# Order of the GpSimd constant fills at the start of a fused layernorm and adjacency-attention kernel

A Trainium2 kernel in raw Bass, reviewed for correctness before it was run.

## The reference

~~~python
import numpy as np
import jax
import jax.numpy as jnp
def _softmax(x, axis=-1):
    return jax.nn.softmax(x, axis=axis)
def _gelu(x):
    return jax.nn.gelu(x, approximate=True)
def _silu(x):
    return jax.nn.silu(x)
def _sigmoid(x):
    return jax.nn.sigmoid(x)
def _layernorm(x, axis=-1, eps=1e-05):
    m = jnp.mean(x, axis=axis, keepdims=True)
    v = jnp.var(x, axis=axis, keepdims=True)
    return (x - m) / jnp.sqrt(v + eps)
def _scatter_add(tgt, idx, src, axis=0):
    return tgt.at[idx].add(src)
def _segment_sum(src, seg, n):
    return jax.ops.segment_sum(src, seg, n)
kernel_name = 'mk_adj_preln_d1_adj_r2_b2a7dd'
def setup_inputs(seed: int=0):
    np.random.seed(seed)
    _w = jnp.asarray
    def _rec_inputs():
        import jax
        import jax.numpy as jnp
        _gk = jax.random.key(seed)
        x = 7.22e-05 + 1 * jax.random.normal(jax.random.fold_in(_gk, 1), (4096, 512), jnp.float32)
        _a = jax.random.bernoulli(jax.random.fold_in(_gk, 2), 0.00195312, (4096, 4096))
        _a = jnp.logical_or(_a, jnp.swapaxes(_a, -1, -2))
        _a = jnp.logical_or(_a, jnp.eye(4096, dtype=bool))
        _af = _a.astype(jnp.float32)
        adj = _af
        return (x, adj)
    x, adj = _rec_inputs()
    def _L0_gnn_setup():
        import jax, jax.numpy as jnp
        import numpy as np
        N = 4096
        D = 512
        key = jax.random.key(seed)
        ks = jax.random.split(key, 13)
        w_scale = 1.0 / np.sqrt(D)
        inp = {'query': jax.random.normal(ks[0], (N, D), dtype=jnp.float32), 'key': jax.random.normal(ks[1], (N, D), dtype=jnp.float32), 'value': jax.random.normal(ks[2], (N, D), dtype=jnp.float32), 'adj_matrix': jax.random.randint(ks[3], (N, N), 0, 2).astype(jnp.float32), 'Wq': jax.random.normal(ks[4], (D, D), dtype=jnp.float32) * w_scale, 'bq': jax.random.normal(ks[5], (D,), dtype=jnp.float32) * 0.01, 'Wk': jax.random.normal(ks[6], (D, D), dtype=jnp.float32) * w_scale, 'bk': jax.random.normal(ks[7], (D,), dtype=jnp.float32) * 0.01, 'Wv': jax.random.normal(ks[8], (D, D), dtype=jnp.float32) * w_scale, 'bv': jax.random.normal(ks[9], (D,), dtype=jnp.float32) * 0.01, 'Wm': jax.random.normal(ks[10], (D, D), dtype=jnp.float32) * w_scale, 'bm': jax.random.normal(ks[11], (D,), dtype=jnp.float32) * 0.01}
        return inp
    _L0_gnn_all = _L0_gnn_setup()
    _L0_gnn_in = {k: v for k, v in _L0_gnn_all.items() if k in ('key', 'value', 'Wq', 'bq', 'Wk', 'bk', 'Wv', 'bv', 'Wm', 'bm')}
    del _L0_gnn_all
    return {'x': x, 'adj': adj, 'L0_gnn_key': _L0_gnn_in['key'], 'L0_gnn_value': _L0_gnn_in['value'], 'L0_gnn_Wq': _L0_gnn_in['Wq'], 'L0_gnn_bq': _L0_gnn_in['bq'], 'L0_gnn_Wk': _L0_gnn_in['Wk'], 'L0_gnn_bk': _L0_gnn_in['bk'], 'L0_gnn_Wv': _L0_gnn_in['Wv'], 'L0_gnn_bv': _L0_gnn_in['bv'], 'L0_gnn_Wm': _L0_gnn_in['Wm'], 'L0_gnn_bm': _L0_gnn_in['bm']}
def reference(x, adj, L0_gnn_key, L0_gnn_value, L0_gnn_Wq, L0_gnn_bq, L0_gnn_Wk, L0_gnn_bk, L0_gnn_Wv, L0_gnn_bv, L0_gnn_Wm, L0_gnn_bm):
    import jax
    import jax.numpy as jnp
    def _L0_gnn_ref(query, key, value, adj_matrix, Wq, bq, Wk, bk, Wv, bv, Wm, bm):
        import jax, jax.numpy as jnp
        import numpy as np
        N = 4096
        D = 512
        q = query @ Wq.T + bq
        k = key @ Wk.T + bk
        v = value @ Wv.T + bv
        scale = q.shape[0] ** 0.5
        scores = jnp.einsum('nd,md->nm', q, k) / scale
        adj_scores = scores * adj_matrix
        adj_scores = jnp.where(jnp.abs(adj_scores) < 1e-05, -1000000000.0, adj_scores)
        prob = jax.nn.softmax(adj_scores, axis=-1)
        x = jnp.einsum('nm,md->nd', prob, v)
        return x @ Wm.T + bm
    h = jnp.maximum(_layernorm(x, axis=-1), 0.0)
    x = x + _L0_gnn_ref(h, L0_gnn_key, L0_gnn_value, adj, L0_gnn_Wq, L0_gnn_bq, L0_gnn_Wk, L0_gnn_bk, L0_gnn_Wv, L0_gnn_bv, L0_gnn_Wm, L0_gnn_bm)
    return x
_drawn_inputs = setup_inputs
def setup_inputs(seed=0):
    import zlib
    import numpy as np
    out = dict(_drawn_inputs(seed))
    spreads = {}
    factors = {'L0_gnn_bq': 64.0, 'L0_gnn_bk': 64.0, 'L0_gnn_bv': 6.089, 'L0_gnn_bm': 5.69}
    for name, (base, spread) in spreads.items():
        noise = np.random.default_rng([zlib.crc32(name.encode()), seed]).standard_normal(out[name].shape)
        drawn = base * np.exp(spread * noise) if base else spread * noise
        out[name] = jnp.asarray(drawn.astype(out[name].dtype))
    for name, factor in factors.items():
        out[name] = (out[name] * factor).astype(out[name].dtype)
    return out
~~~

## The kernel before

This version failed with a data race:

~~~text
RaceCondition: Single-core race (core 0)
READ(eps) without proper synchronization with prior op WRITE(eps) which is Pool instruction #7, but this READ is only synchronized with Pool instructions through #5.
Prior Instruction I-358 :  PL Memset out=[dt.float32@eps_set:[[1, 128], [1, 1]]] mode=Const constant=925353388 
Current Instruction I-364 :  PL TensorTensor wait:S[stats_ready]>=1 out=[dt.float32@rstd_set:[[2, 128], [1, 1]]] in=[dt.float32@mv_set+1:[[2, 128], [1, 1]], dt.float32@eps_set:[[1, 128], [1, 1]]] op=AluOpType.add  update:S[var_ready]++1
~~~

~~~python
import concourse.bass as bass
from concourse import mybir
from contextlib import ExitStack
def adjacency_attention(nc, x, adj, key, value, Wq, bq, Wk, bk, Wv, bv, Wm, bm, out):
    fp32 = mybir.dt.float32
    fp16 = mybir.dt.float16
    i32 = mybir.dt.int32
    ALU = mybir.AluOpType
    ACT = mybir.ActivationFunctionType
    X = mybir.AxisListType.X
    ABSMAX = bass.bass_isa.ReduceOp.absmax
    P = 128
    N, D = x.shape
    M = key.shape[0]
    ND = D // P
    CW = 512
    CM = CW // P
    NC = M // CW
    NB = N // P
    STEPS = NB * NC
    PASS = 2 * NC
    NPASS = STEPS // PASS
    LAG_T = 9
    LAG_V = 10
    NPAIR = NC // 2
    ADJ_SLOTS = 4
    EPS = 1e-5
    ROOT = float(N) ** 0.5
    TOP = 8192.0
    PSCALE = 16384.0
    EXPONENT = 0x7F800000
    assert ROOT == 64.0 and NC == 8 and N % (2 * P) == 0 and M % CW == 0 and D == 4 * P
    ctx = ExitStack()
    with ctx:
        def sb(name, shape, dt=fp32):
            return ctx.enter_context(nc.sbuf_tensor(name, shape, dt))
        def sem(name):
            return ctx.enter_context(nc.semaphore(name))
        Kbuf = sb("Kbuf", [P, NC * 2048])
        Vbuf = sb("Vbuf", [P, M // P * D])
        Zbuf = sb("Zbuf", [P, 2, NC * CW])
        adjb = sb("adjb", [P, ADJ_SLOTS, CW])
        A_sb = sb("A_sb", [P, ND, D])
        B_sb = sb("B_sb", [P, ND, D])
        xq = sb("xq", [P, D])
        ho = sb("ho", [P, ND, P])
        osb = sb("osb", [P, D])
        xr = sb("xr", [P, D])
        qT = sb("qT", [P, 2, 2, ND, P], fp16)
        pT = sb("pT", [P, 2, 2, CM, P], fp16)
        drop = sb("drop", [P, CW])
        qbias = sb("qbias", [P, D])
        obias = sb("obias", [P, D])
        ident = sb("ident", [P, P])
        bqc = sb("bqc", [P, ND])
        bkc = sb("bkc", [P, ND])
        bvc = sb("bvc", [P, ND])
        wcol = sb("wcol", [P, ND + 1])
        kmax = sb("kmax", [P, NC])
        vsum = sb("vsum", [P, NC + 2])
        kst = sb("kst", [P, 7])
        vst = sb("vst", [P, 7])
        bn = sb("bn", [P, 6])
        mv = sb("mv", [P, 2])
        rstd = sb("rstd", [P, 2])
        mhalf = sb("mhalf", [P, 1])
        eps = sb("eps", [P, 1])
        qst = sb("qst", [P, 4])
        rs = sb("rs", [P, 2, 4])
        unit = sb("unit", [P, 2])
        cmx = sb("cmx", [P, 2, NC])
        smx = sb("smx", [P, 2, 3])
        psums = sb("psums", [P, 2, NPAIR])
        rsum = sb("rsum", [P, 2])
        def bank(name):
            return ctx.enter_context(nc.psum_tensor(name, [P, 512], fp32))
        S = [bank("S0"), bank("S1")]
        T = [bank("T0"), bank("T1")]
        O = [bank("O0"), bank("O1")]
        M0, M1 = bank("M0"), bank("M1")
        z0, z1 = Zbuf[:, 0, :], Zbuf[:, 1, :]
        Wq_sb = z0[:, 0:2048].rearrange("p (k d) -> p k d", k=ND)
        Wk_sb = z0[:, 2048:4096].rearrange("p (k d) -> p k d", k=ND)
        bqrep = z1[:, 0:512].rearrange("p (k n) -> p k n", k=ND)
        bvrep = z1[:, 512:1024].rearrange("p (k n) -> p k n", k=ND)
        ones = z1[:, 1024:1152]
        bmrow = z1[0:1, 1152:1664]
        VW = M // P * D - 3 * 2048
        Wv_sb = Vbuf[:, VW:VW + 2048].rearrange("p (k d) -> p k d", k=ND)
        Wm_sb = Vbuf[:, VW + 2048:VW + 4096].rearrange("p (k d) -> p k d", k=ND)
        WmT = Vbuf[:, VW + 4096:VW + 6144].rearrange("p (k d) -> p k d", k=ND)
        V_CLEAR = 4
        assert (2 + CM * V_CLEAR) * D <= VW
        START = [S[0], S[1], T[0], T[1]]
        N_WEIGHT_BANKS = 3 * ND + 3
        V_FIRST = 2
        def k_stage(g):
            at = Kbuf[:, (g + 1) * 2048:(g + 2) * 2048] if g < NC - 1 else z1[:, 2048:4096]
            return at.rearrange("p (j d) -> p j d", j=CM)
        def k_pair(g, half, s):
            at = (g * 2 + half) * ND * CW + s * CW
            return Kbuf[:, :].bitcast(fp16)[:, at:at + CW]
        V_PARTS = [(g * CM, CM) for g in range(NC - 1)] + [(M // P - 4, 2), (M // P - 2, 1), (M // P - 1, 1)]
        def v_stage(j, n=1):
            if j >= M // P - 2:
                return (xr, osb)[j - (M // P - 2)][:, :]
            return Vbuf[:, (j + 2) * D:(j + 2 + n) * D]
        def v_pair(j, half):
            at = (2 * j + half) * D
            return Vbuf[:, :].bitcast(fp16)[:, at:at + D]
        def blk(ap, s):
            return ap[:, s * P:(s + 1) * P]
        w_in = [sem(f"w_in_{n}") for n in ("qk", "v", "m")]
        b_in = sem("b_in")
        k_in = [sem(f"k_in{g}") for g in range(NC)]
        v_in = [sem(f"v_in{g}") for g in range(len(V_PARTS))]
        x_in = sem("x_in")
        x2_in = sem("x2_in")
        adj_in = [sem(f"adj_in{s}") for s in range(ADJ_SLOTS)]
        stored = sem("stored")
        ident_ready = sem("ident_ready")
        reps_ready = sem("reps_ready")
        start_mm = sem("start_mm")
        start_free = sem("start_free")
        ones_ready = sem("ones_ready")
        kmax_ready = sem("kmax_ready")
        k_small = sem("k_small")
        k_all = sem("k_all")
        k_hi = sem("k_hi")
        v_small = sem("v_small")
        v_sum = sem("v_sum")
        v_all = sem("v_all")
        v_hi = sem("v_hi")
        v_ready = sem("v_ready")
        bn_ready = sem("bn_ready")
        stats_ready = sem("stats_ready")
        var_ready = sem("var_ready")
        rstd_ready = sem("rstd_ready")
        xn_ready = sem("xn_ready")
        xT_done = sem("xT_done")
        hT_ready = sem("hT_ready")
        qp_done = sem("qp_done")
        q_small = sem("q_small")
        q_scaled = sem("q_scaled")
        qTp_done = sem("qTp_done")
        q_hi = sem("q_hi")
        q_ready = sem("q_ready")
        scores_done = sem("scores_done")
        z1_ready = sem("z1_ready")
        abs_ready = sem("abs_ready")
        drop_ready = sem("drop_ready")
        cmax_ready = sem("cmax_ready")
        rowmax_ready = sem("rowmax_ready")
        smax_ready = sem("smax_ready")
        exp_done = sem("exp_done")
        pT_done = sem("pT_done")
        p_hi = sem("p_hi")
        p_lo = sem("p_lo")
        pv_done = sem("pv_done")
        rsum_ready = sem("rsum_ready")
        osb_ready = sem("osb_ready")
        oTp_done = sem("oTp_done")
        oT_ready = sem("oT_ready")
        outp_done = sem("outp_done")
        xr_ready = sem("xr_ready")
        res_ready = sem("res_ready")
        Q_SMALL = 8
        def wait(eng, s, v):
            if not (isinstance(v, int) and v <= 0):
                eng.wait_ge(s, v)
        class Step:
            def __init__(self, i, j):
                self.t, self.j, self.c, self.p = PASS * i + j, j, j % NC, (j // NC) % 2
                self.b = 2 * i + j // NC
                fixed = isinstance(i, int)
                t, b = (self.t, self.b) if fixed else (PASS + j, 2 + j // NC)
                late = fixed and i > 0
                self.has_scores = not late or t < STEPS
                self.has_max = t >= 1 and (not late or t - 1 < STEPS)
                self.has_T = t >= LAG_T and (not late or t - LAG_T < STEPS)
                self.has_V = t >= LAG_V and (not late or t - LAG_V < STEPS)
                self.has_prep = not late or b + 1 < NB
                self.has_exp = b >= 1 and (not late or b - 1 < NB)
                self.has_out = b >= 2 and (not late or b - 2 < NB)
                self.more_adj = not late or t + ADJ_SLOTS < STEPS
                self.more_x = not late or b + 2 < NB
                self.pair = NPAIR * 2 * i + (j - LAG_T) // 2
                self.adj_n = (PASS // ADJ_SLOTS) * i + j // ADJ_SLOTS
        LAST = LAG_V + 5
        def run(engine, step):
            for j in range(PASS):
                step(Step(0, j))
            with engine.Fori(1, NPASS - 1) as i:
                for j in range(PASS):
                    step(Step(i, j))
            for j in range(PASS):
                step(Step(NPASS - 1, j))
            for j in range(LAST):
                step(Step(NPASS, j))
        block = ctx.enter_context(nc.Block())
        @block.sync
        def _(sp):
            def load_adj(b, c, slot):
                sp.dma_start(adjb[:, slot, :], adj[bass.ds(b * P, P), c * CW:(c + 1) * CW])\
                    .then_inc(adj_in[slot], 16)
            kv = key.rearrange("(g j p) d -> g p j d", p=P, j=CM)
            vv = value.rearrange("(j p) d -> p j d", p=P)
            sp.dma_start(Wq_sb, Wq.rearrange("(p k) d -> p k d", k=ND)).then_inc(w_in[0], 16)
            sp.dma_start(Wk_sb, Wk.rearrange("(p k) d -> p k d", k=ND)).then_inc(w_in[0], 16)
            sp.dma_start(xq[:, :], x[0:P, :]).then_inc(x_in, 16)
            for g in range(NC):
                sp.dma_start(k_stage(g), kv[g, :, :, :]).then_inc(k_in[g], 16)
            sp.dma_start(Wv_sb, Wv.rearrange("(p k) d -> p k d", k=ND)).then_inc(w_in[1], 16)
            sp.dma_start(Wm_sb, Wm.rearrange("(k p) d -> p k d", p=P)).then_inc(w_in[2], 16)
            for t in range(ADJ_SLOTS):
                load_adj(0, t, t)
            for g, (j, m) in enumerate(V_PARTS):
                if g == V_CLEAR:
                    sp.wait_ge(start_mm, N_WEIGHT_BANKS)
                sp.dma_start(v_stage(j, m).rearrange("p (j d) -> p j d", j=m), vv[:, j:j + m, :])\
                    .then_inc(v_in[g], 16)
            sp.wait_ge(qTp_done, 1)
            sp.dma_start(xq[:, :], x[P:2 * P, :]).then_inc(x_in, 16)
            def step(s):
                if s.has_scores and s.more_adj:
                    wait(sp, z1_ready, s.t + 1)
                    load_adj(s.b + (s.c + ADJ_SLOTS) // NC, (s.c + ADJ_SLOTS) % NC, s.j % ADJ_SLOTS)
                if s.c == 0 and s.has_out:
                    o = s.b - 2
                    wait(sp, stored, 16 * o)
                    sp.dma_start(xr[:, :], x[bass.ds(o * P, P), :]).then_inc(x2_in, 16)
                if s.c == 6 and s.more_x:
                    wait(sp, qTp_done, s.b + 2)
                    sp.dma_start(xq[:, :], x[bass.ds((s.b + 2) * P, P), :]).then_inc(x_in, 16)
                if s.c == 7 and s.has_out:
                    o = s.b - 2
                    wait(sp, res_ready, o + 1)
                    sp.dma_start(out[bass.ds(o * P, P), :], xr[:, :]).then_inc(stored, 16)
            run(sp, step)
            sp.wait_ge(res_ready, NB)
            sp.dma_start(out[(NB - 1) * P:NB * P, :], xr[:, :]).then_inc(stored, 16)
            sp.wait_ge(stored, 16 * NB)
        @block.gpsimd
        def _(pool):
            pool.memset(ident[:, :], 0.0).then_inc(ident_ready, 1)
            pool.memset(mhalf[:, :], -0.5)
            pool.memset(eps[:, :], EPS)
            pool.wait_ge(ident_ready, 1)
            pool.affine_select(out=ident[:, :], in_=ident[:, :], compare_op=ALU.not_equal, fill=1.0,
                               base=0, pattern=[[-1, P]], channel_multiplier=1).then_inc(ident_ready, 1)
            def rstd_of(n):
                wait(pool, stats_ready, n)
                nc.gpsimd.tensor_tensor(rstd[:, 0:1], mv[:, 1:2], eps[:, :], ALU.add).then_inc(var_ready, 1)
                wait(pool, var_ready, n)
                nc.gpsimd.tensor_tensor(rstd[:, 1:2], rstd[:, 0:1], mhalf[:, :], ALU.pow).then_inc(rstd_ready, 1)
            rstd_of(1)
            pool.wait_ge(k_small, 1)
            nc.gpsimd.partition_all_reduce(kst[:, 1:2], kst[:, 0:1], P, ABSMAX).then_inc(k_all, 1)
            pool.wait_ge(v_small, 1)
            nc.gpsimd.partition_all_reduce(vst[:, 1:2], vst[:, 0:1], P, ABSMAX).then_inc(v_all, 1)
            def step(s):
                if s.c == 0 and s.has_prep:
                    rstd_of(s.b + 2)
                if s.c == 2 and s.has_out:
                    wait(pool, x2_in, 16 * (s.b - 1))
                    nc.gpsimd.tensor_tensor(xr[:, :], xr[:, :], obias[:, :], ALU.add).then_inc(xr_ready, 1)
            run(pool, step)
        @block.tensor
        def _(pe):
            def split_product(ps, lhs, rhs, start, stop):
                nc.tensor.matmul(ps, lhs[0], rhs[0], start=start, stop=False)
                nc.tensor.matmul(ps, lhs[0], rhs[1], start=False, stop=False)
                return nc.tensor.matmul(ps, lhs[1], rhs[0], start=False, stop=stop)
            def transpose_x(n):
                wait(pe, xn_ready, n)
                wait(pe, q_ready, n - 1)
                for s in range(ND):
                    last = nc.tensor.transpose(blk(M0, s), blk(xq, s), ident[:, :])
                last.then_inc(xT_done, 1)
            def project_q(n, out_before):
                wait(pe, hT_ready, n)
                for s in range(ND):
                    nc.tensor.matmul(M0[:, 0:1], ho[:, s, :], wcol[:, s:s + 1], start=(s == 0), stop=(s == ND - 1))
                wait(pe, res_ready, out_before)
                for s in range(ND):
                    last = nc.tensor.matmul(M1[:, :], ho[:, s, :], A_sb[:, s, :], start=(s == 0), stop=(s == ND - 1))
                last.then_inc(qp_done, 1)
            def transpose_q(n):
                wait(pe, q_scaled, n)
                for s in range(ND):
                    last = nc.tensor.transpose(blk(M0, s), blk(xq, s), ident[:, :])
                last.then_inc(qTp_done, 1)
            def free(n):
                wait(pe, start_free, n - 3)
            pe.wait_ge(w_in[0], 32)
            n = 0
            for s in range(ND):
                free(n)
                for k in range(ND):
                    last = nc.tensor.matmul(START[n % 4][:, :], Wq_sb[:, k, s * P:(s + 1) * P], Wk_sb[:, k, :],
                                            start=(k == 0), stop=(k == ND - 1))
                last.then_inc(start_mm, 1)
                n += 1
            free(n)
            pe.wait_ge(reps_ready, 1)
            for k in range(ND):
                last = nc.tensor.matmul(START[n % 4][:, :], bqrep[:, k, :], Wk_sb[:, k, :], start=(k == 0), stop=(k == ND - 1))
            last.then_inc(start_mm, 1)
            n += 1
            free(n)
            for s in range(ND + 1):
                for k in range(ND):
                    lhs = Wq_sb[:, k, s * P:(s + 1) * P] if s < ND else bqrep[:, k, :]
                    last = nc.tensor.matmul(START[n % 4][:, s:s + 1], lhs, bkc[:, k:k + 1], start=(k == 0), stop=(k == ND - 1))
            last.then_inc(start_mm, 1)
            n += 1
            pe.wait_ge(ident_ready, 2)
            transpose_x(1)
            pe.wait_ge(start_free, ND + 2)
            project_q(1, 0)
            pe.wait_ge(w_in[2], 16)
            wmv = Wm_sb.rearrange("f s (e k) -> f s k e", k=ND)
            for k in range(ND):
                free(n)
                for s in range(ND):
                    last = nc.tensor.transpose(blk(START[n % 4], s), wmv[:, s, k, :], ident[:, :])
                last.then_inc(start_mm, 1)
                n += 1
            pe.wait_ge(w_in[1], 16)
            for s in range(ND):
                free(n)
                if s == 0:
                    pe.wait_ge(start_free, n)
                for k in range(ND):
                    last = nc.tensor.matmul(START[n % 4][:, :], Wv_sb[:, k, s * P:(s + 1) * P], WmT[:, k, :],
                                            start=(k == 0), stop=(k == ND - 1))
                last.then_inc(start_mm, 1)
                n += 1
            free(n)
            for k in range(ND):
                nc.tensor.matmul(START[n % 4][:, :], bvrep[:, k, :], WmT[:, k, :], start=(k == 0), stop=False)
            nc.tensor.matmul(START[n % 4][:, :], ones[0:1, :], bmrow, start=False, stop=True).then_inc(start_mm, 1)
            n += 1
            assert n == N_WEIGHT_BANKS
            for g in range(NC):
                pe.wait_ge(k_in[g], 16)
                for s in range(ND):
                    free(n)
                    for m in range(CM):
                        last = nc.tensor.transpose(blk(START[n % 4], m), k_stage(g)[:, m, s * P:(s + 1) * P], ident[:, :])
                    last.then_inc(start_mm, 1)
                    n += 1
            transpose_q(1)
            pe.wait_ge(start_free, n)
            def step(s):
                if s.has_scores:
                    if s.c == 0:
                        wait(pe, q_ready, s.b + 1)
                    wait(pe, z1_ready, s.t - 1)
                    for f in range(ND):
                        last = split_product(S[s.j % 2][:, :], [qT[:, s.p, h, f, :] for h in range(2)],
                                             [k_pair(s.c, h, f) for h in range(2)], f == 0, f == ND - 1)
                    last.then_inc(scores_done, 1)
                if s.has_T:
                    ju = s.j - LAG_T
                    if ju % 2 == 0:
                        wait(pe, exp_done, s.pair + 1)
                    wait(pe, p_lo, s.t - LAG_T - 1)
                    probs = Zbuf[:, (ju // NC) % 2, (ju % NC) * CW:(ju % NC + 1) * CW]
                    for m in range(CM):
                        last = nc.tensor.transpose(blk(T[ju % 2], m), blk(probs, m), ident[:, :])
                    last.then_inc(pT_done, 1)
                if s.has_V:
                    jw = s.j - LAG_V
                    wait(pe, p_lo, s.t - LAG_V + 1)
                    if jw % NC == 0:
                        wait(pe, osb_ready, s.b - 2)
                    if isinstance(s.t, int) and s.t < PASS:
                        wait(pe, v_ready, (jw + 1) * CM if s.t < PASS - 1 else M // P)
                    for m in range(CM):
                        tile = (jw % NC) * CM + m
                        last = split_product(O[(jw // NC) % 2][:, :], [pT[:, jw % 2, h, m, :] for h in range(2)],
                                             [v_pair(tile, h) for h in range(2)],
                                             jw % NC == 0 and m == 0, jw % NC == NC - 1 and m == CM - 1)
                    last.then_inc(pv_done, 1)
                if s.c == 2 and s.has_prep:
                    transpose_x(s.b + 2)
                if s.c == 3 and s.has_prep:
                    project_q(s.b + 2, s.b - 2)
                if s.c == 4 and s.has_out:
                    o = s.b - 2
                    wait(pe, osb_ready, o + 1)
                    if s.has_prep:
                        wait(pe, q_small, Q_SMALL * (s.b + 1) + 1)
                    wait(pe, res_ready, o)
                    for f in range(ND):
                        last = nc.tensor.transpose(blk(M1, f), blk(osb, f), ident[:, :])
                    last.then_inc(oTp_done, 1)
                if s.c == 5 and s.has_prep:
                    transpose_q(s.b + 2)
                if s.c == 6 and s.has_out:
                    wait(pe, oT_ready, s.b - 1)
                    for f in range(ND):
                        last = nc.tensor.matmul(M1[:, :], ho[:, f, :], B_sb[:, f, :], start=(f == 0), stop=(f == ND - 1))
                    last.then_inc(outp_done, 1)
            run(pe, step)
        @block.scalar
        def _(act):
            act.dma_start(bqc[:, :], bq.rearrange("(p k) -> p k", k=ND)).then_inc(b_in, 16)
            act.dma_start(bkc[:, :], bk.rearrange("(p k) -> p k", k=ND)).then_inc(b_in, 16)
            act.dma_start(bvc[:, :], bv.rearrange("(p k) -> p k", k=ND)).then_inc(b_in, 16)
            act.dma_start(bmrow, bm.rearrange("(a n) -> a n", a=1)).then_inc(b_in, 16)
            def h_T(n, out_before):
                wait(act, xT_done, n)
                wait(act, outp_done, out_before)
                nc.scalar.activation(ho[:, :, :].rearrange("p s n -> p (s n)"), M0[:, :], ACT.Relu).then_inc(hT_ready, 1)
            def q_high(n, p):
                wait(act, qTp_done, n)
                nc.scalar.activation(qT[:, p, 0, :, :].rearrange("p s n -> p (s n)"), M0[:, :], ACT.Copy).then_inc(q_hi, 1)
            n = 0
            def out_of(dst, width=512, scale=1.0):
                nonlocal n
                act.wait_ge(start_mm, n + 1)
                nc.scalar.activation(dst, START[n % 4][:, 0:width], ACT.Copy, scale=scale).then_inc(start_free, 1)
                n += 1
            for s in range(ND):
                out_of(A_sb[:, s, :])
            out_of(qbias[:, :])
            out_of(wcol[:, :], ND + 1, 1.0 / ROOT)
            h_T(1, 0)
            for k in range(ND):
                out_of(WmT[:, k, :])
            for s in range(ND):
                out_of(B_sb[:, s, :])
            out_of(obias[:, :])
            act.wait_ge(k_small, 5)
            for g in range(NC):
                for s in range(ND):
                    act.wait_ge(start_mm, n + 1)
                    nc.scalar.activation(k_pair(g, 0, s), START[n % 4][:, :], ACT.Copy,
                                         scale=kst[:, 4:5]).then_inc(k_hi, 1)
                    n += 1
            q_high(1, 0)
            for g, (j, m) in enumerate(V_PARTS):
                act.wait_ge(v_in[g], 16)
                if g > 0:
                    act.wait_ge(v_sum, g)
                scrap = pT[:, :, :, :, :].rearrange("p a b m n -> p (a b m n)")[:, 0:m * D]
                nc.scalar.activation(scrap, v_stage(j, m), ACT.Abs, scale=2.0 ** -14,
                                     accum_out=vsum[:, g:g + 1]).then_inc(v_sum, 1)
            def value_high(j):
                if j == 0:
                    act.wait_ge(v_small, 5)
                if j >= 2:
                    act.wait_ge(v_ready, j - 1)
                nc.scalar.activation(v_pair(j, 0), v_stage(j), ACT.Copy, scale=vst[:, 4:5]).then_inc(v_hi, 1)
            def step(s):
                if s.has_T:
                    ju = s.j - LAG_T
                    wait(act, pT_done, s.t - LAG_T + 1)
                    wait(act, pv_done, s.t - LAG_T - 1)
                    nc.scalar.activation(pT[:, ju % 2, 0, :, :].rearrange("p m n -> p (m n)"), T[ju % 2][:, :],
                                         ACT.Copy, scale=PSCALE).then_inc(p_hi, 1)
                if s.has_scores:
                    wait(act, z1_ready, s.t + 1)
                    wait(act, cmax_ready, s.t)
                    nc.scalar.activation(drop[:, :], Zbuf[:, s.p, s.c * CW:(s.c + 1) * CW], ACT.Abs).then_inc(abs_ready, 1)
                if s.c % 2 == 0 and s.has_exp:
                    k, pp = s.c // 2, 1 - s.p
                    if k == 0:
                        wait(act, smax_ready, 2 * s.b)
                    at = Zbuf[:, pp, 2 * k * CW:2 * (k + 1) * CW]
                    nc.scalar.activation(at, at, ACT.Exp, bias=smx[:, pp, 1:2], scale=smx[:, pp, 2:3],
                                         accum_out=psums[:, pp, k:k + 1]).then_inc(exp_done, 1)
                if isinstance(s.t, int) and V_FIRST <= s.t < V_FIRST + NC:
                    for j in range((s.t - V_FIRST) * CM, (s.t - V_FIRST + 1) * CM):
                        value_high(j)
                if s.c == 2 and s.has_prep:
                    h_T(s.b + 2, s.b - 2)
                if s.c == 4 and s.has_out:
                    wait(act, oTp_done, s.b - 1)
                    if s.has_prep:
                        wait(act, qp_done, s.b + 2)
                    nc.scalar.activation(ho[:, :, :].rearrange("p s n -> p (s n)"), M1[:, :], ACT.Copy).then_inc(oT_ready, 1)
                if s.c == 5 and s.has_prep:
                    q_high(s.b + 2, 1 - s.p)
            run(act, step)
        @block.vector
        def _(dve):
            def row_stats(n):
                wait(dve, x_in, 16 * n)
                nc.vector.bn_stats(bn[:, :], xq[:, :]).then_inc(bn_ready, 1)
            def mean_var():
                nc.vector.bn_aggr(mv[:, :], bn[:, :]).then_inc(stats_ready, 1)
            def normalise(n):
                wait(dve, rstd_ready, n)
                nc.vector.tensor_scalar(xq[:, :], xq[:, :], mv[:, 0:1], rstd[:, 1:2], ALU.subtract, ALU.mult)\
                    .then_inc(xn_ready, 1)
            def row_scales(n, p):
                first = Q_SMALL * (n - 1)
                wait(dve, qp_done, n)
                nc.vector.tensor_tensor(xq[:, :], M1[:, :], qbias[:, :], ALU.add).then_inc(q_small, 1)
                wait(dve, q_small, first + 1)
                nc.vector.tensor_reduce(qst[:, 0:1], xq[:, :], X, ALU.max, apply_absolute_value=True).then_inc(q_small, 1)
                wait(dve, q_small, first + 2)
                nc.vector.tensor_scalar_max(qst[:, 1:2], qst[:, 0:1], 2.0 ** -20).then_inc(q_small, 1)
                wait(dve, q_small, first + 3)
                nc.vector.tensor_scalar(qst[:, 2:3].bitcast(i32), qst[:, 1:2].bitcast(i32), EXPONENT, None,
                                        ALU.bitwise_and).then_inc(q_small, 1)
                wait(dve, q_small, first + 4)
                nc.vector.reciprocal(qst[:, 3:4], qst[:, 2:3]).then_inc(q_small, 1)
                nc.vector.tensor_scalar(unit[:, p:p + 1], qst[:, 2:3], kunit, None, ALU.mult).then_inc(q_small, 1)
                wait(dve, q_small, first + 5)
                nc.vector.tensor_scalar(rs[:, p, 0:1], qst[:, 3:4], kper, None, ALU.mult).then_inc(q_small, 1)
                wait(dve, q_small, first + 7)
                nc.vector.tensor_scalar(rs[:, p, 3:4], M0[:, 0:1], wcol[:, ND:ND + 1], rs[:, p, 0:1], ALU.add, ALU.mult)
                nc.vector.tensor_scalar(rs[:, p, 1:2], rs[:, p, 0:1], 1e-5, None, ALU.mult)
                nc.vector.tensor_scalar(rs[:, p, 2:3], rs[:, p, 0:1], -1e9, None, ALU.mult).then_inc(q_small, 1)
                nc.vector.tensor_scalar(xq[:, :], xq[:, :], qst[:, 3:4], TOP, ALU.mult, ALU.mult).then_inc(q_scaled, 1)
            def q_low(n, p):
                wait(dve, q_hi, n)
                nc.vector.tensor_tensor(qT[:, p, 1, :, :].rearrange("p s n -> p (s n)"), M0[:, :],
                                        qT[:, p, 0, :, :].rearrange("p s n -> p (s n)"), ALU.subtract).then_inc(q_ready, 1)
            kscale, kunit, kper = kst[:, 4:5], kst[:, 5:6], kst[:, 6:7]
            vscale, vunit = vst[:, 4:5], vst[:, 5:6]
            dve.wait_ge(b_in, 64)
            nc.vector.memset(ones, 1.0).then_inc(ones_ready, 1)
            dve.wait_ge(ones_ready, 1)
            for k in range(ND):
                nc.vector.tensor_scalar(bqrep[:, k, :], ones, bqc[:, k:k + 1], None, ALU.mult)
                last = nc.vector.tensor_scalar(bvrep[:, k, :], ones, bvc[:, k:k + 1], None, ALU.mult)
            last.then_inc(reps_ready, 1)
            row_stats(1)
            dve.wait_ge(bn_ready, 1)
            mean_var()
            normalise(1)
            def scale_of(st, chain, reduced, least, top, unit_of):
                dve.wait_ge(reduced, 1)
                nc.vector.tensor_scalar_max(st[:, 0:1], st[:, 1:2], least).then_inc(chain, 1)
                dve.wait_ge(chain, 2)
                nc.vector.tensor_scalar(st[:, 2:3].bitcast(i32), st[:, 0:1].bitcast(i32), EXPONENT, None,
                                        ALU.bitwise_and).then_inc(chain, 1)
                dve.wait_ge(chain, 3)
                nc.vector.reciprocal(st[:, 3:4], st[:, 2:3]).then_inc(chain, 1)
                nc.vector.tensor_scalar(st[:, 5:6], st[:, 2:3], unit_of, None, ALU.mult)
                dve.wait_ge(chain, 4)
                nc.vector.tensor_scalar(st[:, 4:5], st[:, 3:4], top, None, ALU.mult)
                nc.vector.tensor_scalar(st[:, 6:7], st[:, 3:4], 1.0 / unit_of, None, ALU.mult).then_inc(chain, 1)
            for g in range(NC):
                dve.wait_ge(k_in[g], 16)
                last = nc.vector.tensor_reduce(kmax[:, g:g + 1], k_stage(g).rearrange("p j d -> p (j d)"), X, ALU.max,
                                               apply_absolute_value=True)
            last.then_inc(kmax_ready, 1)
            dve.wait_ge(kmax_ready, 1)
            nc.vector.tensor_reduce(kst[:, 0:1], kmax[:, :], X, ALU.max).then_inc(k_small, 1)
            scale_of(kst, k_small, k_all, 2.0 ** -40, TOP, 1.0 / (TOP * TOP * ROOT))
            dve.wait_ge(k_small, 5)
            row_scales(1, 0)
            n = N_WEIGHT_BANKS
            for g in range(NC):
                for s in range(ND):
                    dve.wait_ge(k_hi, g * ND + s + 1)
                    nc.vector.scalar_tensor_tensor(out=k_pair(g, 1, s), in0=START[n % 4][:, :], scalar=kscale,
                                                   in1=k_pair(g, 0, s), op0=ALU.mult, op1=ALU.subtract)\
                        .then_inc(start_free, 1)
                    n += 1
            q_low(1, 0)
            def value_low(j):
                dve.wait_ge(v_hi, j + 1)
                nc.vector.scalar_tensor_tensor(out=v_pair(j, 1), in0=v_stage(j), scalar=vscale,
                                               in1=v_pair(j, 0), op0=ALU.mult, op1=ALU.subtract).then_inc(v_ready, 1)
            def step(s):
                r = s.p
                z = Zbuf[:, r, s.c * CW:(s.c + 1) * CW]
                if s.c == 0 and s.has_prep:
                    row_stats(s.b + 2)
                if s.has_scores:
                    if s.c == 0:
                        wait(dve, q_small, Q_SMALL * (s.b + 1))
                        if s.has_prep:
                            wait(dve, bn_ready, s.b + 2)
                    wait(dve, scores_done, s.t + 1)
                    wait(dve, adj_in[s.j % ADJ_SLOTS], 16 * (s.adj_n + 1))
                    wait(dve, pT_done, s.t - PASS + 1)
                    wait(dve, drop_ready, s.t)
                    nc.vector.scalar_tensor_tensor(out=z, in0=S[s.j % 2][:, :], scalar=rs[:, r, 3:4],
                                                   in1=adjb[:, s.j % ADJ_SLOTS, :], op0=ALU.add, op1=ALU.mult)\
                        .then_inc(z1_ready, 1)
                if s.c == 0 and s.has_prep:
                    mean_var()
                if s.has_max:
                    if not s.has_scores:
                        wait(dve, drop_ready, s.t)
                    q, c = (s.j - 1) // NC % 2, (s.j - 1) % NC
                    last = Zbuf[:, q, c * CW:(c + 1) * CW]
                    nc.vector.tensor_tensor_reduce(out=last, in0=drop[:, :], in1=last, scale=1.0, scalar=-3.4e38,
                                                   op0=ALU.add, op1=ALU.max, accum_out=cmx[:, q, c:c + 1])\
                        .then_inc(cmax_ready, 1)
                    if s.c == 0:
                        wait(dve, cmax_ready, s.t)
                        nc.vector.tensor_reduce(smx[:, q, 0:1], cmx[:, q, :], X, ALU.max).then_inc(rowmax_ready, 1)
                        wait(dve, exp_done, NPAIR * (s.b - 2))
                        nc.vector.tensor_copy(smx[:, q, 2:3], unit[:, q:q + 1]).then_inc(smax_ready, 1)
                        wait(dve, rowmax_ready, s.b)
                        nc.vector.tensor_scalar(smx[:, q, 1:2], smx[:, q, 0:1], unit[:, q:q + 1], -1.0,
                                                ALU.mult, ALU.mult).then_inc(smax_ready, 1)
                if s.has_T:
                    ju = s.j - LAG_T
                    wait(dve, p_hi, s.t - LAG_T + 1)
                    nc.vector.scalar_tensor_tensor(out=pT[:, ju % 2, 1, :, :].rearrange("p m n -> p (m n)"),
                                                   in0=T[ju % 2][:, :], scalar=PSCALE,
                                                   in1=pT[:, ju % 2, 0, :, :].rearrange("p m n -> p (m n)"),
                                                   op0=ALU.mult, op1=ALU.subtract).then_inc(p_lo, 1)
                if s.has_scores:
                    wait(dve, abs_ready, s.t + 1)
                    nc.vector.tensor_scalar(drop[:, :], drop[:, :], rs[:, r, 1:2], rs[:, r, 2:3], ALU.is_lt, ALU.mult)\
                        .then_inc(drop_ready, 1)
                if isinstance(s.t, int):
                    if s.t == V_FIRST - 1:
                        dve.wait_ge(v_sum, len(V_PARTS))
                        nc.vector.tensor_reduce(vst[:, 0:1], vsum[:, :], X, ALU.add).then_inc(v_small, 1)
                        scale_of(vst, v_small, v_all, 2.0 ** -40, 1.0, 1.0 / PSCALE)
                    if V_FIRST <= s.t < V_FIRST + NC:
                        for j in range((s.t - V_FIRST) * CM, (s.t - V_FIRST + 1) * CM):
                            value_low(j)
                if s.c == 1 and s.has_prep:
                    normalise(s.b + 2)
                if s.c == 1 and s.has_out:
                    o, q = s.b - 2, s.p
                    wait(dve, exp_done, NPAIR * (o + 1))
                    nc.vector.tensor_reduce(rsum[:, 0:1], psums[:, q, :], X, ALU.add).then_inc(rsum_ready, 1)
                    wait(dve, rsum_ready, 2 * o + 1)
                    nc.vector.reciprocal(rsum[:, 1:2], rsum[:, 0:1]).then_inc(rsum_ready, 1)
                    wait(dve, rsum_ready, 2 * o + 2)
                    wait(dve, pv_done, NC * (o + 1))
                    wait(dve, oTp_done, o)
                    nc.vector.tensor_scalar(osb[:, :], O[q][:, :], rsum[:, 1:2], vunit, ALU.mult, ALU.mult)\
                        .then_inc(osb_ready, 1)
                if s.c == 3 and s.has_prep:
                    row_scales(s.b + 2, 1 - s.p)
                if s.c == 5 and s.has_prep:
                    q_low(s.b + 2, 1 - s.p)
                if s.c == 6 and s.has_out:
                    wait(dve, outp_done, s.b - 1)
                    wait(dve, xr_ready, s.b - 1)
                    nc.vector.tensor_tensor(xr[:, :], M1[:, :], xr[:, :], ALU.add).then_inc(res_ready, 1)
            run(dve, step)
_INS = ["x", "adj", "L0_gnn_key", "L0_gnn_value", "L0_gnn_Wq", "L0_gnn_bq", "L0_gnn_Wk", "L0_gnn_bk",
        "L0_gnn_Wv", "L0_gnn_bv", "L0_gnn_Wm", "L0_gnn_bm"]
_OUTS = [((4096, 512), "float32")]
def kernel(**inputs):
    import numpy as _np
    import concourse.bacc as _bacc
    from concourse import mybir as _mybir
    from concourse.bass_utils import run_bass_kernel_spmd as _run
    nc = _bacc.Bacc("TRN2", target_bir_lowering=False, num_devices=1)
    arrays, args = {}, []
    for name in _INS:
        a = _np.ascontiguousarray(inputs[name])
        arrays[f"in_{name}_dram"] = a
        args.append(nc.dram_tensor(f"in_{name}_dram", a.shape, _mybir.dt.from_np(a.dtype), kind="ExternalInput").ap())
    for i, (shape, dtype) in enumerate(_OUTS):
        dt = _mybir.dt.from_np(_np.dtype(dtype))
        args.append(nc.dram_tensor(f"out_{i}_dram", shape, dt, kind="ExternalOutput").ap())
    adjacency_attention(nc, *args)
    r = _run(nc, [arrays], core_ids=[0])
    return r.results[0]["out_0_dram"]
~~~

## The change

The GpSimd engine fills three constants before the pipeline starts: the transpose identity, the exponent -0.5 and the layernorm epsilon. The change issues the two small fills first and the identity fill last. The existing wait on `ident_ready` then covers all three, so the layernorm `add` and `pow` on GpSimd read settled constants without a new semaphore.

~~~diff
--- before.py
+++ after.py
@@ -241,11 +241,11 @@
             sp.dma_start(out[(NB - 1) * P:NB * P, :], xr[:, :]).then_inc(stored, 16)
             sp.wait_ge(stored, 16 * NB)
         @block.gpsimd
         def _(pool):
-            pool.memset(ident[:, :], 0.0).then_inc(ident_ready, 1)
             pool.memset(mhalf[:, :], -0.5)
             pool.memset(eps[:, :], EPS)
+            pool.memset(ident[:, :], 0.0).then_inc(ident_ready, 1)
             pool.wait_ge(ident_ready, 1)
             pool.affine_select(out=ident[:, :], in_=ident[:, :], compare_op=ALU.not_equal, fill=1.0,
                                base=0, pattern=[[-1, P]], channel_multiplier=1).then_inc(ident_ready, 1)
             def rstd_of(n):
~~~

## The check

The check is the build for the chip, then a run in the instruction-level simulator with its race detector on. The run must end, and the outputs must be finite and agree with the reference within bounds. The ways it can end:

A. it passes
B. a data race: two accesses to the same memory (SBUF, PSUM or DRAM) that nothing orders, a PSUM bank conflict among them
C. a semaphore race: a wait that different increments can meet, or an increment or clear that is not ordered with a wait and can change what the wait sees
D. deadlock or hang: instructions wait on each other for ever, whether the build finds the cycle, the simulator stops, or the run times out
E. NaN or inf turns up in an output or on the way
F. wrong values: finite, but they differ from the reference by more than the check allows
G. a read of memory that was never written or still holds another tile's data, or an access out of bounds
H. the build refuses the kernel: no space, an operand or instruction that the hardware rules do not allow, or a check of the builder such as low-precision accumulation
I. the chip stops the program with an error

## The review, before the run

**The reported race.** The Trainium skill (GPSIMD Engine Reference) says that program order alone does not make one Pool instruction wait for the one before it. The detector agrees: it wanted a wait that covers the `eps` fill.

- In the old order `ident` was Pool #5, `mhalf` #6 and `eps` #7. `pool.wait_ge(ident_ready, 1)` therefore reached only #5.
- In the new order `mhalf` is #5, `eps` #6 and `ident` #7. The same wait reaches #7.
- The message says "through #5", so the detector counts an engine's completions as a prefix. The `add` on `eps` and the later `pow` on `mhalf` are both covered.
- `ident_ready` still goes 1, 2. `affine_select` still waits for 1 and PE still waits for 2.

The old run stopped early, so everything after this point needs its own check.

**Other Pool work.**
- `rstd[:, 0:1]` to `pow` is ordered by `var_ready`. Reuse of `rstd` is ordered by `stats_ready`, which DVE raises after its previous `normalise`.
- `obias` is written by ACT. Pool reaches it through `v_small`, which DVE raises after `v_sum` from ACT, later than `out_of(obias)`.

**Setup.**
- `start_free` gets 15 increments from ACT, then 32 from DVE. The first DVE increment follows `k_hi`, which follows all of ACT's, so each count has one meaning. PE's final wait is 47.
- `k_pair(g)` covers the bytes of `k_stage(g-1)`. ACT waits `start_mm` n+1, past those transposes, and `k_small` 5, past the DVE maxima.
- `v_pair(j)` covers `v_stage(j-2)`, ordered by `act.wait_ge(v_ready, j - 1)`.
- V parts 0 to 3 end at slot 18, below the weights at slot 20. Later parts wait for `start_mm` 15.
- The scratch writes into `pT` are chained by `v_sum`.

**Small DVE chains.** `row_scales` raises `q_small` exactly 8 times, and each dependent read has its wait. `scale_of` reaches 5. `vunit` has no direct wait, but v_small 5 → ACT → `v_hi` → DVE orders it.

**Main loop, step t.**
- S bank: PE waits `z1_ready` t-1, the consumer two steps back.
- `Zbuf`: DVE waits `pT_done` t-15, the transpose of step t-16.
- T and `pT`: `p_lo` t-10 and `pv_done` t-10 protect the two slots.
- `drop`: ACT waits `cmax_ready` t; DVE waits `abs_ready` t+1 and `drop_ready` t.
- Exp of a pair is at step 8(b+1)+2k, and PE uses it one step later.
- O bank: at c==2 PE waits `osb_ready` b-2, the previous user of that parity.
- M0: `q_ready`, `hT_ready`, `q_scaled` and `q_hi` order its users.
- M1: `res_ready`, `q_small` 8(b+1)+1, `oT_ready` and `outp_done` order its users. No two engines share either bank unordered.
- `xr`: load after `stored` 16·o, Pool add, DVE add, store. Its first reload follows `z1_ready` 17, long after `value_low(30)`.

**Trip counts.** The passes are i=0, 1..14, 15 and a 15-step drain. Block 31's last PV is at drain j=9, where `pv_done` reaches 256 as `NC * (o + 1)` asks. Its result is at j=14 and its store follows the loop. Adjacency slots count 4i + j//4, one DMA in flight each.

**Deadlock.** At t=1 DVE raises `v_small` before it waits on `rstd_ready` 2, and Pool needs them in that order. At c==1 and c==2 the waits run forward only. No cycle found.

**Numerics.** Powers of two scale the fp16 pairs: K and q stay under 16384 and probabilities at or under 16384. The masked value is about -1e9 after unscaling, and the diagonal keeps each row live. The 1e-5 cut expects far fewer than one flipped edge.

**Build and space.** SBUF use is about 206.5 KiB. The change adds no instruction, and the old version built.

**Least trusted place.** The lagged indices in `Step` with its dynamic loop, because the old run never showed that they work. The counts worked out above agree.

Chances: A 84%, B 6%, C 1%, D 2%, E 1%, F 4%, G 1%, H 1%, I 0%.

Forecast: A.

## The result

The version passed the check.

## Why

The earlier run decides the changed area. Its report says the read of `eps` was "only synchronized with Pool instructions through #5", while the fill was "Pool instruction #7". The three fills stand in a row and `eps` came third. So `ident` was #5, and `pool.wait_ge(ident_ready, 1)` reached only that far.

With the identity fill last, the fills take #5 (`mhalf`), #6 (`eps`) and #7 (`ident`), since nothing before them changed. The same wait now reaches #7. The read in `nc.gpsimd.tensor_tensor(rstd[:, 0:1], mv[:, 1:2], eps[:, :], ALU.add)` follows that wait on Pool and is covered for every `n`. The pass agrees with counting completions on one engine as a prefix.

The read of `mhalf` has a second guard. `wait(pool, var_ready, n)` waits for an `add` that stands after all three fills. By the same counting, moving `eps` alone should have been enough. That variant is not run.

By the same counting, a small slip would have brought a race report back. Had `.then_inc(ident_ready, 1)` stayed on the first line, now `mhalf`, the wait would reach only #5. Both `affine_select`'s read of `ident` and the read of `eps` would then be uncovered. Not run.

The DVE code uses the same idiom and passes:

- In `row_scales`, the writes of `rs[:, p, 3:4]` and `rs[:, p, 1:2]` carry no increment. The later write of `rs[:, p, 2:3]` raises `q_small` to its eighth count, and `wait(dve, q_small, Q_SMALL * (s.b + 1))` covers all three.
- In `scale_of`, `st[:, 4:5]` and `st[:, 5:6]` are covered by the increment on `st[:, 6:7]`, which brings the chain to 5.

The riskiest places outside the change are the lagged reuses, which the old run did not show to be right:

- **`Zbuf`.** Step t overwrites the piece of step t-16. `wait(dve, pT_done, s.t - PASS + 1)` asks for t-15 transposes, that is steps 0 to t-16. By the code, this wait is not the tight one: at step t-1 DVE has already waited for `p_hi` at t-9, which ACT raises after `pT_done` t-9, so the transpose of step t-16 is done even without it.
- **`pT` and T banks.** Two slots each. `wait(act, pv_done, s.t - LAG_T - 1)` and `wait(pe, p_lo, s.t - LAG_T - 1)` both ask for t-10, which covers the last user of the slot.
- **M1.** The q projection waits with `wait(pe, res_ready, out_before)`. The output transposes wait for `q_small` at 8(b+1)+1, which is DVE's read of M1 in `row_scales`.
- **Scales.** S carries the score, without the `bk` term that `rs[:, p, 3:4]` adds, times `rs[:, p, 0:1]`, because `kper` is TOP·TOP·ROOT over the key's power of two. The threshold and the -1e9 are multiplied by the same factor. `unit` undoes it inside Exp. A factor missing from one of them would have moved the mask or the softmax.

The pass shows these held in one simulated run with the check's inputs. It does not show each wait to be necessary, nor how near the error came to the bounds.

## On a chip

Nothing shown ran on a chip. The GPSIMD page of the Trainium skill warns about a Pool instruction that reads partitions a different core wrote; here, by the code, the `add` reads `eps` partition by partition, and the wait on the later fill's completion stands in between, though the page does not say outright that a later completion proves earlier fills have landed. Timing is open, and so is the accuracy of the real Exp table, for which the ScalarE page measures errors of up to 165 ULP on inputs in [1,2).

## The review in hindsight

The review forecast the pass, and one step decided it: reading "through #5" as a prefix of Pool completions and renumbering the fills. "In the new order `mhalf` is #5, `eps` #6 and `ident` #7. The same wait reaches #7." That turned the tool message into a count that could be checked against the diff.

It then did not stop at the repaired line. It treated the old run as silent on everything later and worked through the lagged waits, the semaphore totals and the drain steps. That is what a pass needs, because a first race report can hide others.

One point could have been sharper. The review credits the new order with covering both `eps` and `mhalf`. The wait on `var_ready` already placed the `pow` after the `mhalf` fill, so only `eps` was exposed in the old order. This does not alter the forecast.

## What to carry to other kernels

When a race report gives the number a read is synchronized through, number the producers in program order and see which one carries the increment. An increment on the last of several producers on one engine covered the earlier ones here, as the race detector counts; on the first of them it covered none of the later ones. After any reordering, check again which instruction each wait now reaches, and check the code after the reported place separately, since the earlier report says nothing about it.
